# A change to a kernel

A Trainium2 kernel in raw Bass. Each change is traced through the code before it is run; then its result is given, and at the end why.

## The inputs

From the reference program:

~~~python
kernel_name = 'mk_decoder_preln_d1_seqx_r8_2b5367'
~~~

The reference program's inputs, by name, type and shape:

~~~text
x: float32 [16, 64, 512]
ctx_4096: float32 [16, 64, 512]
mask_1x1xSxS2_ff0: float32 [1, 1, 64, 64]
L0_xattn_Wq: float32 [4096, 512]
L0_xattn_Wk: float32 [1024, 512]
L0_xattn_Wv: float32 [1024, 512]
L0_xattn_Wo: float32 [512, 4096]
L0_xattn_q_norm_w: float32 [128]
L0_xattn_k_norm_w: float32 [128]
L0_ffn_gate_w: float32 [16, 512]
L0_ffn_bias: float32 [16]
L0_ffn_Wg: float32 [16, 256, 512]
L0_ffn_Wu: float32 [16, 256, 512]
L0_ffn_Wd: float32 [16, 512, 256]
L0_ffn_Sg: float32 [256, 512]
L0_ffn_Su: float32 [256, 512]
L0_ffn_Sd: float32 [512, 256]
~~~

## The kernel

This version passes the check below. Parts that the changes do not touch are left out, as marked.

~~~python
from contextlib import ExitStack
import concourse.bass as bass
from concourse import mybir
F32 = mybir.dt.float32
F16 = mybir.dt.float16
BF16 = mybir.dt.bfloat16
I32 = mybir.dt.int32
ALU = mybir.AluOpType
ACT = mybir.ActivationFunctionType
AX = mybir.AxisListType
P = 128
B, S, D = 16, 64, 512
T = B * S
NT = T // P
KC = D // P
H, G, HD = 32, 8, 128
HG = H // G
E, I = 16, 256
TOPK = 4
SHARED = E
IC = I // P
SW = 112
TS = 2 * SW
TILES = (T * TOPK + E * (TS - 1)) // TS
NS = 2 * TILES
NTK = NT * TOPK
NJT = -(-T // TS)
HI8 = 8
HROW = D + E
# ... lines 30 to 35 stand in the diff
BANK = 512
ACT_ROWS = range(1, 12, 2)
DVE_ROWS = [n for n in range(B) if n not in ACT_ROWS]
def rows_to(rows, n):
    return sum(m <= n for m in rows)
def ev(i, per, j):
    return i * per + (j + 1)
def decoder_kernel(nc, x_half, ctx_t, mask, wq, wkv, wo, qk_norm, gate_t, bias, wgu, wd, h_rows, out):
    with ExitStack() as ctx:
        def sb(name, shape, dt=F32):
            return ctx.enter_context(nc.sbuf_tensor(name, shape, dt))
        def sem(name):
            return ctx.enter_context(nc.semaphore(name))
        ps = ctx.enter_context(nc.psum_tensor("ps", [P, 8, BANK], F32))
        ident = sb("ident", [P, P])
        swap = sb("swap", [P, P])
        blockmask = sb("blockmask", [P, 32])
        ident16 = sb("ident16", [P, P], BF16)
        blockmask16 = sb("blockmask16", [P, 32], BF16)
        ones = sb("ones", [P, P], F16)
        eps_ln = sb("eps_ln", [P, 1])
        eps_q = sb("eps_q", [P, 1])
        mask_sb = sb("mask_sb", [P, S])
        norm_sb = sb("norm_sb", [P, 2])
        wqk = sb("wqk", [P, 1])
        gate_st = sb("gate_st", [P, KC, E])
        gate_hi = sb("gate_hi", [P, KC, E], F16)
        gate_lo = sb("gate_lo", [P, KC, E], F16)
        bias_sb = sb("bias_sb", [P, E])
        bnst = sb("bnst", [P, B, 2, 6])
        mv = sb("mv", [P, B, 2])
        msum = sb("msum", [P, B, 2])
        mtmp = sb("mtmp", [P, B])
        mean = sb("mean", [P, B])
        lnvar = sb("lnvar", [P, B])
        rstd = sb("rstd", [P, B])
        shift_ln = sb("shift_ln", [P, B])
        smx = sb("smx", [P, 4, 16])
# ... lines 74 to 106 left out
        wq_hi = sb("wq_hi", [P, KC, BANK], F16)
        wq_lo = sb("wq_lo", [P, KC, BANK], F16)
# ... lines 109 to 112 left out
        wo_hi = sb("wo_hi", [P, HG, D], F16)
        wo_lo = sb("wo_lo", [P, HG, D], F16)
# ... lines 115 to 132 left out
        wgu_hi, wgu_lo = (wo_hi, wq_hi), (wo_lo, wq_lo)
# ... lines 134 to 169 left out
        before = sb("before", [P, E, E])
# ... lines 171 to 217 left out
        ssq_q_ps, ssq_k_ps, pT_ps, pv_ps, o_ps = (
            sem("ssq_q_ps"), sem("ssq_k_ps"), sem("pT_ps"), sem("pv_ps"), sem("o_ps"))
        q_hi_done, sq32_done, sq_hi_done, sq_split, q_split = (
            sem("q_hi_done"), sem("sq32_done"), sem("sq_hi_done"), sem("sq_split"), sem("q_split"))
        scaled, masked, max_done, shifted, exp_done = (
            sem("scaled"), sem("masked"), sem("max_done"), sem("shifted"), sem("exp_done"))
        sum_done, inv_done, prob_done = sem("sum_done"), sem("inv_done"), sem("prob_done")
        pT_hi_done, pT_split, o_hi_done, o_split = (
            sem("pT_hi_done"), sem("pT_split"), sem("o_hi_done"), sem("o_split"))
        k32_done, ksq32_done, ksq_hi_done, ksq_split = (
            sem("k32_done"), sem("ksq32_done"), sem("ksq_hi_done"), sem("ksq_split"))
        v_hi_done, v_split, k_norm, k_hi_done, k_split = (
            sem("v_hi_done"), sem("v_split"), sem("k_norm"), sem("k_hi_done"), sem("k_split"))
        ln_q, rq_done, ln_k, rk_done, o_added = (
            sem("ln_q"), sem("rq_done"), sem("ln_k"), sem("rk_done"), sem("o_added"))
# ... lines 233 to 243 left out
        gathered = [sem(f"gathered{i}") for i in range(2)]
# ... lines 245 to 264 left out
        def _(sp):
            xh_d = x_half.rearrange("p (n l) -> p n l", n=B)
            for j in range(4):
                sp.dma_start(xh[:, 4 * j:4 * j + 4, :], xh_d[:, 4 * j:4 * j + 4, :]).then_inc(x_in[j], 16)
            sp.dma_start(ctx_st, ctx_t.rearrange("p (k t) -> p k t", k=KC)).then_inc(ctx_in, 16)
            sp.dma_start(wq_st[:, :, :], wq[0]).then_inc(wq_in, 16)
            sp.dma_start(wkv_st[:, :, :], wkv[0]).then_inc(wkv_in, 16)
            sp.dma_start(wo_st[:, :, :], wo[0]).then_inc(wo_in, 16)
            x_pairs = xh.rearrange("p (t b) l -> p t b l", b=2)
            sp.wait_ge(x1_done, 8)
            for half in range(2):
                for b in range(2):
                    sp.dma_start(x_res[b * S:(b + 1) * S, :, half * HALF:(half + 1) * HALF],
                                 x_pairs[half * S:(half + 1) * S, :, b, :]).then_inc(x1_moved, 16)
            with sp.Fori(1, G) as g:
                sp.wait_ge(wq_split, g * KC)
                sp.dma_start(wq_st[:, :, :], wq[g]).then_inc(wq_in, 16)
                sp.wait_ge(wkv_split, g * 2)
                sp.dma_start(wkv_st[:, :, :], wkv[g]).then_inc(wkv_in, 16)
                sp.wait_ge(wo_split, g * HG)
                sp.dma_start(wo_st[:, :, :], wo[g]).then_inc(wo_in, 16)
            sp.wait_ge(ssq_q_ps, G)
            sp.dma_start(wgu_st[0], wgu[SHARED]).then_inc(wgu_in[0], 16)
            sp.dma_start(wd_st[0], wd[SHARED]).then_inc(wd_in[0], 16)
            rows = h_rows.rearrange("(t p) d -> p t d", p=P)
            sp.wait_ge(h_done, NT)
            sp.dma_start(rows[:, :, 0:D], h_tok).then_inc(h_stored, 16)
            for i in range(2):
                sp.dma_start(out[T + i * SW:T + (i + 1) * SW, :], h_tok[0:SW, i, :]).then_inc(h_stored, 16)
            sp.wait_ge(cw_done, 1)
            sp.dma_start(rows[:, :, D:HROW], cw[:, :, :]).then_inc(h_stored, 16)
            def load_expert(n, par):
                e = sp.value_load(eid_int[0:1, bass.ds(n, 1)], min_val=0, max_val=E - 1)
                return (wgu[bass.ds(e, 1), :, :, :].rearrange("o p k n -> p (o k) n"),
                        wd[bass.ds(e, 1), :, :, :].rearrange("o p k n -> p (o k) n"))
            def load_gate_up(r, par, src):
                sp.wait_ge(wgu_split, (r - 1) * KC)
                sp.dma_start(wgu_st[par], src).then_inc(wgu_in[par], 16)
            def load_down(r, par, src):
                sp.wait_ge(wd_split, (r - 1) * IC)
                sp.dma_start(wd_st[par], src).then_inc(wd_in[par], 16)
            def load_round(r, par):
                gu_src, d_src = load_expert(r - 1, par)
                load_gate_up(r, par, gu_src)
                load_down(r, par, d_src)
            sp.wait_ge(eid_done, 1)
            first = load_expert(0, 1)
            sp.dma_start(wgu_st[1], first[0]).then_inc(wgu_in[1], 16)
# ... lines 313 to 321 stand in the diff
                if t == NT // 2:
                    sp.wait_ge(gathered[0], 64)
                    load_gate_up(4, 0, fourth[0])
                    load_down(3, 1, third[1])
                sp.wait_ge(d_added, t + 1)
                sp.dma_start(out[t * P:(t + 1) * P, :], x_res[:, t, :]).then_inc(stored, 16)
            load_down(4, 0, fourth[1])
            with sp.Fori(2, TILES // 2) as m:
                load_round(2 * m + 1, 1)
                load_round(2 * m + 2, 0)
            if TILES % 2:
                load_round(TILES, 1)
            sp.wait_ge(scattered, 2 * 16 * TILES)
        @block.gpsimd
        def _(pool):
            pool.memset(ident[:, :], 0.0).then_inc(zeroed, 1)
            pool.memset(swap[:, :], 0.0).then_inc(zeroed, 1)
            pool.memset(blockmask[:, :], 0.0).then_inc(zeroed, 1)
            pool.memset(ones[:, :], 1.0).then_inc(consts, 1)
            pool.memset(eps_ln[:, :], EPS).then_inc(consts, 1)
            pool.memset(eps_q[:, :], 4096.0 * HD * EPS).then_inc(consts, 1)
            pool.wait_ge(zeroed, 3)
            pool.affine_select(out=ident[:, :], in_=ident[:, :], compare_op=ALU.not_equal, fill=1.0,
                               base=0, pattern=[[-1, P]], channel_multiplier=1).then_inc(consts, 1)
            pool.affine_select(out=swap[:, 0:64], in_=swap[:, 0:64], compare_op=ALU.not_equal, fill=1.0,
                               base=-64, pattern=[[-1, 64]], channel_multiplier=1).then_inc(consts, 1)
            pool.affine_select(out=swap[:, 64:128], in_=swap[:, 64:128], compare_op=ALU.not_equal, fill=1.0,
                               base=0, pattern=[[-1, 64]], channel_multiplier=1).then_inc(consts, 1)
            for q in range(4):
                rows = slice(32 * q, 32 * q + 32)
                pool.wait_ge(consts, 6 + 2 * q)
                pool.affine_select(out=blockmask[rows, 0:16], in_=blockmask[rows, 0:16], compare_op=ALU.is_ge,
                                   fill=NEG, base=15, pattern=[[0, 16]], channel_multiplier=-1).then_inc(consts, 1)
                pool.wait_ge(consts, 7 + 2 * q)
                pool.affine_select(out=blockmask[rows, 16:32], in_=blockmask[rows, 16:32], compare_op=ALU.is_ge,
                                   fill=NEG, base=-16, pattern=[[0, 16]], channel_multiplier=1).then_inc(consts, 1)
            pool.wait_ge(consts, 14)
            iotas = [0]
# ... lines 360 to 390 left out
            for c in range(KC):
                pool.wait_ge(weights_scaled, 2 + c + 1)
                pool.tensor_tensor(wq_lo[:, c, :], wq_st[:, c, :], wq_hi[:, c, :], ALU.subtract).then_inc(wq_split, 1)
# ... lines 394 to 396 left out
            def mask_add(i, b):
                pool.wait_ge(scaled, ev(i, 4, b))
# ... lines 399 to 446 left out
            def gather(r, par, copies):
# ... lines 448 to 450 left out
                for h in range(2):
                    pool.indirect_dma_start(h_slot[par][0:SW, h, :], None, h_rows, bass.IndirectOffsetOnAxis(
                        ap=from_now[0:SW, par, h:h + 1], axis=0)).then_inc(gathered[par], 16)
# ... lines 454 to 492 left out
        def _(act):
# ... lines 494 to 517 left out
            def wq_chunk(c):
                act.activation(wq_hi[:, c, :], wq_st[:, c, :], ACT.Copy, scale=WS).then_inc(wq_hi_done, 1)
# ... lines 520 to 584 left out
            def heads_hi(i, t):
                act.wait_ge(pv_ps, ev(i, NT, t))
                act.activation(o_hi[:, :, t, :, :].rearrange("p h b s -> p b h s"),
                               ps[:, 0:2, 0:256].rearrange("p b (h s) -> p b h s", s=S),
                               ACT.Copy).then_inc(o_hi_done, 1)
# ... lines 590 to 595 left out
            def k_scale(p, th, bank):
                act.wait_ge(ssq_k_ps, ev(p, 2, th))
                act.activation(rk[:, th, :], ps[:, bank, :], ACT.Ln, scale=1.0 / (16 * HD),
                               bias=eps_ln[:, :]).then_inc(ln_k, 1)
                act.wait_ge(ln_k, ev(p, 2, th))
                act.activation(rk[:, th, :], rk[:, th, :], ACT.Exp, scale=-0.5).then_inc(rk_done, 1)
            def k_hi_part(p, th):
                act.wait_ge(k_norm, ev(p, 2, th))
                act.activation(k_hi[:, th * BANK:(th + 1) * BANK], k32[:, th, :], ACT.Copy).then_inc(k_hi_done, 1)
            def q_rms(p):
                act.wait_ge(ssq_q_ps, p + 1)
                act.activation(rq[:, :], ps[:, 3, 0:32], ACT.Ln, scale=WS * WS / 16, bias=eps_q[:, :]).then_inc(ln_q, 1)
                act.wait_ge(ln_q, p + 1)
                act.activation(rq[:, :], rq[:, :], ACT.Exp, scale=-0.5).then_inc(rq_done, 1)
            def v_hi_part(p, th, bank):
                act.wait_ge(v_ps, ev(p, 2, th))
                act.activation(v_hi[:, 4 * th:4 * th + 4, :], ps[:, bank, :].rearrange("p (t d) -> p t d", d=HD),
                               ACT.Copy).then_inc(v_hi_done, 1)
            def expert_weights_hi(r, par, c):
                if c == 0:
                    act.wait_ge(wgu_in[par], loaded(r, par))
                act.activation(wgu_hi[par][:, c, :], wgu_st[par][:, c, :], ACT.Copy, scale=WS).then_inc(wgu_hi_done, 1)
            def down_weights_hi(r, par, c):
                if c == 0:
                    act.wait_ge(wd_in[par], loaded(r, par))
                act.activation(wd_hi[par][:, c, :], wd_st[par][:, c, :], ACT.Copy, scale=WS).then_inc(wd_hi_done, 1)
            def out_weights_hi(i, c, hi):
                if c == 0:
                    act.wait_ge(wo_in, 16 * i + 16)
                act.activation(hi[:, c, :], wo_st[:, c, :], ACT.Copy, scale=WS).then_inc(wo_hi_done, 1)
            def iteration(i, att, proj, split):
                p = i + 1
                for k in range(8):
                    if proj:
                        q_parts(p, k)
                    if not att:
                        if k == 1:
                            k_scale(p, 1, 7)
                        if k in (3, 4):
# ... lines 635 to 652 stand in the diff
                    probs_hi(i, 1)
                    k_parts(p, 1)
                    heads_hi(i, 0)
                if proj:
                    q_rms(p)
                if att and proj:
                    k_scale(p, 0, 4)
                for t in range(NT if att or split else 0):
                    if att and t + 2 < NT:
                        probs_hi(i, t + 2)
                    if split and t < KC:
                        if t == 0:
                            act.wait_ge(wq_in, 16 * (i + 3))
                        wq_chunk(t)
                    if att and proj and not split and t < HG:
# ... lines 668 to 673 stand in the diff
                        down_weights_hi(0, 0, t - KC)
                    if att and t + 1 < NT:
                        heads_hi(i, t + 1)
                    if att and proj and t == 0:
                        k_scale(p, 1, 5)
                    if split and att and t >= 6:
                        v_hi_part(p, t - 6, t - 2)
                    if not proj and t >= 1:
                        third_norm(t - 1)
                    if not proj and t >= 3:
                        transposed_hi(NT, t - 3, 4 + (t - 3) % 2)
                if split:
                    act.wait_ge(wkv_in, 16 * (i + 3))
                    wkv_chunk(0)
                    wkv_chunk(1)
            def third_norm(t):
                ln_rstd(3 + t, slice(t, t + 1))
            k_parts(0, 0)
            k_parts(0, 1)
            ln_rstd(2, slice(0, B))
            normalise_rows(2, lambda n: h2[:, n, :], h2_act)
            for t in range(NT):
                transposed_hi(0, t, t % 4)
            v_hi_part(0, 0, 6)
            k_scale(0, 0, 7)
            iteration(-1, False, True, True)
            with act.Fori(0, G - 2) as i:
                iteration(i, True, True, True)
            iteration(G - 2, True, True, False)
            iteration(G - 1, True, False, False)
            third_norm(NT - 1)
            for t in range(NT - 3, NT):
                transposed_hi(NT, t, 4 + t % 2)
            act.wait_ge(logits, NT)
            act.activation(score[:, :, :], ps[:, 7, 0:NT * E].rearrange("p (t e) -> p t e", e=E), ACT.Exp,
                           scale=-1.0 / WS).then_inc(sig_exp, 1)
            def z_hi_part(u):
                act.wait_ge(z32_done, u + 1)
# ... lines 712 to 780 left out
        def _(dve):
# ... lines 782 to 822 left out
            def wq_lo_chunk(c):
                dve.scalar_tensor_tensor(wq_lo[:, c, :], wq_st[:, c, :], WS, wq_hi[:, c, :],
# ... lines 825 to 867 left out
            def v_lo_part(p, th, bank):
                dve.wait_ge(v_hi_done, ev(p, 2, th))
                dve.tensor_tensor(v_lo[:, 4 * th:4 * th + 4, :], ps[:, bank, :].rearrange("p (t d) -> p t d", d=HD),
                                  v_hi[:, 4 * th:4 * th + 4, :], ALU.subtract).then_inc(v_split, 1)
# ... lines 872 to 877 left out
            v_lo_part(0, 0, 6)
# ... lines 879 to 885 left out
            def scale_scores(i, b):
# ... lines 887 to 889 left out
                dve.tensor_tensor(prob[:, b, :].rearrange("p (g k) -> p g k", k=S),
                                  ps[:, b, :].rearrange("p (g k) -> p g k", k=S),
                                  rq[:, 8 * b:8 * b + 8].unsqueeze(2).to_broadcast([P, 8, S]),
                                  ALU.mult).then_inc(scaled, 1)
            def row_max(i, b):
                dve.wait_ge(masked, ev(i, 4, b))
                dve.tensor_reduce(rowmax[:, b, :], prob[:, b, :].rearrange("p (g k) -> p g k", k=S),
                                  AX.X, ALU.max).then_inc(max_done, 1)
            def normalise(i, b):
                t = prob[:, b, :].rearrange("p (g k) -> p g k", k=S)
                dve.wait_ge(exp_done, ev(i, 4, b))
                dve.tensor_reduce(rowsum[:, b, :], t, AX.X, ALU.add).then_inc(sum_done, 1)
                dve.wait_ge(sum_done, ev(i, 4, b))
                dve.reciprocal(rowinv[:, b, :], rowsum[:, b, :]).then_inc(inv_done, 1)
                dve.wait_ge(inv_done, ev(i, 4, b))
                dve.tensor_tensor(t, t, rowinv[:, b, :].unsqueeze(2).to_broadcast([P, 8, S]),
                                  ALU.mult).then_inc(prob_done, 1)
# ... lines 907 to 910 left out
            def heads_lo(i, t):
                dve.wait_ge(o_hi_done, ev(i, NT, t))
                dve.tensor_tensor(o_lo[:, :, t, :, :].rearrange("p h b s -> p b h s"),
                                  ps[:, 0:2, 0:256].rearrange("p b (h s) -> p b h s", s=S),
                                  o_hi[:, :, t, :, :].rearrange("p h b s -> p b h s"),
                                  ALU.subtract).then_inc(o_split, 1)
            def add_output(i, t):
                dve.wait_ge(o_ps, ev(i, NT, t))
                dve.scalar_tensor_tensor(x_res[:, t, :], ps[:, 2 + t % 2, :], 1.0 / (WS * WS), x_res[:, t, :],
                                         ALU.mult, ALU.add).then_inc(o_added, 1)
# ... lines 921 to 939 left out
            def third_stats(t):
                dve.wait_ge(o_added, ev(G - 1, NT, t))
                then(dve.bn_stats(bnst[:, t, 0, :], x_res[:, t, :]))
                then(dve.bn_aggr(mv[:, t, :], bnst[:, t, 0:1, :]))
                dve.tensor_copy(lnvar[:, t:t + 1], mv[:, t, 1:2]).then_inc(var_ready, 1)
            def third_norm(t):
                dve.wait_ge(rstd_ready, 3 + t)
                dve.tensor_scalar(h_tok[:, t, :], x_res[:, t, :], mv[:, t, 0:1], rstd[:, t:t + 1],
                                  ALU.subtract, ALU.mult).then_inc(h_done, 1)
            def out_weights_lo(i, c, hi, lo):
                dve.wait_ge(wo_hi_done, ev(i, HG, c))
                dve.scalar_tensor_tensor(lo[:, c, :], wo_st[:, c, :], WS, hi[:, c, :],
                                         ALU.mult, ALU.subtract).then_inc(wo_split, 1)
            def iteration(i, att, proj, split):
                p = i + 1
                if att and proj:
                    for b in range(4):
                        scale_scores(i, b)
                for k in range(8 if proj else 0):
                    if att and k < 2:
                        row_max(i, 2 * k)
                        row_max(i, 2 * k + 1)
                    q_lo_part(p, k)
                    if not att:
                        if k in (1, 2):
                            key_norm(p, k - 1)
                        if k in (4, 5):
                            key_lo(p, k - 4)
                        if k == 7:
                            v_lo_part(p, 1, 7)
                    if att and 2 <= k < 6:
                        normalise(i, k - 2)
                    if att and k >= 4:
                        out_weights_lo(i, k - 4, wo_hi, wo_lo)
                if not proj:
                    scale_scores(i, 0)
                    scale_scores(i, 1)
                    row_max(i, 0)
                    scale_scores(i, 2)
                    row_max(i, 1)
# ... lines 980 to 999 stand in the diff
                    if att and t + 2 < NT:
                        probs_lo(i, t + 2)
                    if not proj and t == 0:
                        normalise(i, 3)
                    if att and proj and t in (1, 2):
                        key_norm(p, t - 1)
                    if split and 2 <= t < 2 + KC:
                        dve.wait_ge(wq_hi_done, ev(i + 2, KC, t - 2))
                        wq_lo_chunk(t - 2)
                    if att and proj and not split and 2 <= t < 2 + HG:
                        out_weights_lo(G - 1, t - 2, wq_hi, wq_lo)
                    if att and proj and t in (5, 6):
                        key_lo(p, t - 5)
                    if not proj and 1 <= t < 1 + KC:
                        expert_weights_lo(0, 0, t - 1)
                    if not proj and 1 + KC <= t < 1 + KC + IC:
                        down_weights_lo(0, 0, t - 1 - KC)
                    if att and t + 1 < NT:
                        heads_lo(i, t + 1)
                    if att and split and t >= 6:
                        v_lo_part(p, t - 6, t - 2)
                    if not proj and t >= 2:
# ... lines 1022 to 1028 stand in the diff
                        dve.wait_ge(wkv_hi_done, ev(i + 2, 2, c))
                        wkv_lo_chunk(c)
            iteration(-1, False, True, True)
            dve.wait_ge(x1_moved, 64)
            with dve.Fori(0, G - 2) as i:
                iteration(i, True, True, True)
            iteration(G - 2, True, True, False)
            iteration(G - 1, True, False, False)
            third_stats(NT - 1)
            third_norm(NT - 2)
            transposed_lo(NT, NT - 3, 4 + (NT - 3) % 2)
            third_norm(NT - 1)
            transposed_lo(NT, NT - 2, 4 + (NT - 2) % 2)
            transposed_lo(NT, NT - 1, 4 + (NT - 1) % 2)
            def shared_z(u):
                dve.wait_ge(silu_done, u + 1)
                if u >= 2:
                    dve.wait_ge(z_split, u - 1)
                dve.scalar_tensor_tensor(z32[:, u % 2, :], ps[:, 2 * (u % 3) + 1, :], 1.0 / WS, silu[:, u % 2, :],
                                         ALU.mult, ALU.mult).then_inc(z32_done, 1)
            dve.wait_ge(sig_exp, 1)
            then(dve.tensor_scalar(score[:, :, :], score[:, :, :], 1.0, None, ALU.add))
            then(dve.reciprocal(score[:, :, :], score[:, :, :]))
            then(dve.tensor_tensor(score[:, :, :], score[:, :, :],
                                   bias_sb[:, :].unsqueeze(1).to_broadcast([P, NT, E]), ALU.add))
            for t in range(NT):
                last = dve.max(top8[:, t, :], score[:, t, :])
            then(last)
            then(dve.memset(top8[:, :, TOPK:8], -NEG))
            for t in range(NT):
                last = dve.match_replace(left[:, t, :], top8[:, t, :], score[:, t, :], NEG)
            then(last)
            dve.tensor_tensor(sel[:, :, :], left[:, :, :], score[:, :, :], ALU.not_equal).then_inc(sel_done, 1)
            shared_z(0)
            then(dve.tensor_reduce(wsum[:, :], top8[:, :, 0:TOPK], AX.X, ALU.add))
            then(dve.tensor_scalar(wsum[:, :], wsum[:, :], 1e-20, WS, ALU.add, ALU.mult))
            dve.wait_ge(sel_done, 1)
            dve.tensor_tensor(cw[:, :, :], sel[:, :, :], score[:, :, :], ALU.mult)
# ... lines 1067 to 1139 left out
            def slot_weights(r, par):
                dve.wait_ge(gathered[par], slots_read(r, par))
# ... lines 1142 to 1155 left out
                    slots_lo(r + 1, 1 - par)
                    slot_weights(r + 1, 1 - par)
                if more and n > 1:
                    expert_weights_lo(r + 1, 1 - par, 0)
                    expert_weights_lo(r + 1, 1 - par, 1)
                gated_up(r, n, 0)
                if more and n > 1:
                    expert_weights_lo(r + 1, 1 - par, 2)
                    expert_weights_lo(r + 1, 1 - par, 3)
                gated_up(r, n, 1)
                for c in range(IC):
                    down_weights_lo(r, par, c)
                if more:
                    slot_weights_sum(r + 1, 1 - par, n + 1)
            slot_weights(1, 1)
            slots_lo(1, 1)
            slot_weights_sum(1, 1, 1)
            shared_add(NT - 1)
            rounds(dve, step)
        @block.tensor
        def _(pe):
            def product(dst, terms, chunks):
                n = len(terms) * len(chunks)
                m = 0
                for c in chunks:
                    for lhsT, rhs in terms:
                        last = pe.matmul(dst, lhsT(c), rhs(c), start=(m == 0), stop=(m == n - 1))
                        m += 1
                return last
            def parts(lhs_hi, lhs_lo, rhs_hi, rhs_lo):
                return [(lhs_hi, rhs_hi), (lhs_hi, rhs_lo), (lhs_lo, rhs_hi)]
            pe.wait_ge(consts, 14)
            pe.wait_ge(masks16, 2)
            def keep_clock(n):
                for _ in range(n):
                    pe.matmul(ps[:, 4, :].rearrange("p (j m) -> p j m", m=32), ident16[:, :],
                              blockmask16[:, :].unsqueeze(1).to_broadcast([P, 16, 32]), start=True, stop=True)
            keep_clock(12)
# ... lines 1194 to 1200 stand in the diff
                b = 2 * jh + half
                rows = slice(half * S, half * S + S)
                def add_mask(start, stop):
                    return pe.matmul(ps[:, b, :].rearrange("p (j m) -> p j m", m=32), ident16[:, :],
                                     blockmask16[:, :].unsqueeze(1).to_broadcast([P, 16, 32]), start=start, stop=stop)
                add_mask(start=True, stop=False)
                for j in range(16):
                    for k in range(4):
                        l0 = LG * (16 * jh + j) + 2 * k
                        q2 = hq[rows, l0:l0 + 2, :].rearrange("p l n -> p (l n)")
                        pe.matmul(ps[32 * k:32 * k + 32, b, 32 * j:32 * j + 32], q2, q2, start=False, stop=False)
                add_mask(start=False, stop=True).then_inc(gram, 1)
            def first_transposes(t):
                if t >= 4:
                    pe.wait_ge(qT1_done, t - 3)
                for j in range(4):
                    l0 = LG * (4 * t + j)
                    last = pe.transpose(ps[:, 4 + t % 4, j * P:(j + 1) * P],
                                        hq[:, l0:l0 + LG, :].rearrange("p l n -> p (l n)"), ident[:, :])
                last.then_inc(qT1_ps, 1)
# ... lines 1221 to 1232 stand in the diff
                if jh == 1:
                    pe.wait_ge(s1_shift, 4)
                for u in range(4):
                    for half in range(2):
                        for j in range(4 * u, 4 * u + 4):
                            last = pe.matmul(ps[half * S:half * S + S, 4 * (1 - jh) + u, (j % 4) * P:(j % 4 + 1) * P],
                                             qT1[:, 16 * jh + j, half * S:half * S + S],
                                             p1_diag[2 * jh + half][:, j, :], start=True, stop=True)
                    last.then_inc(msg, 1)
            def transpose_rows(t):
                pe.wait_ge(h2_dve, rows_to(DVE_ROWS, 2 * t + 1))
                pe.wait_ge(h2_act, rows_to(ACT_ROWS, 2 * t + 1))
                if t >= 4:
                    pe.wait_ge(hT_split, t - 3)
                cols = ps[:, t % 4, :].rearrange("p (h k b c) -> p k b h c", h=2, k=2, b=2)
                for b in range(2):
                    for k in range(2):
                        last = pe.transpose(cols[:, k, b, :, :], h2[:, 2 * t + b, k * P:(k + 1) * P], ident[:, :])
                last.then_inc(hT_ps, 1)
            def transpose_tokens(t, bank):
                pe.wait_ge(h_done, t + 1)
                if t >= 2:
                    pe.wait_ge(hT_split, NT + t - 1)
                for c in range(KC):
                    last = pe.transpose(ps[:, bank, c * P:(c + 1) * P], h_tok[:, t, c * P:(c + 1) * P], ident[:, :])
                last.then_inc(hT_ps, 1)
            def scores(i, b):
                if b == 0:
                    pe.wait_ge(q_split, 8 * i + 8)
                    pe.wait_ge(k_split, 2 * i + 2)
                for t in range(2):
                    for m in range(2):
                        for r in range(2):
                            n = 2 * (2 * b + t) + r
                            col = ((t * 2 + m) * 2 + r) * S
                            last = product(
                                ps[:, b, col:col + S],
                                parts(lambda _: q_hi[:, m, n, :, :].rearrange("p h s -> p (h s)"),
# ... lines 1271 to 1274 left out
            def project_q(p, u):
# ... lines 1276 to 1282 left out
                product(ps[:, 4 + u % 2, :],
                        parts(lambda c: wq_hi[:, c, heads], lambda c: wq_lo[:, c, heads],
# ... lines 1285 to 1294 left out
            def project_v(p, th, bank, tiles=range(4)):
                for t in range(4 * th + tiles[0], 4 * th + tiles[-1] + 1):
                    rows = slice(t * P, (t + 1) * P)
                    last = product(ps[:, bank, (t % 4) * HD:(t % 4 + 1) * HD],
                                   parts(lambda c: ctx_hi[:, c, rows], lambda c: ctx_lo[:, c, rows],
                                         lambda c: wkv_hi[:, c, HD:2 * HD], lambda c: wkv_lo[:, c, HD:2 * HD]),
                                   range(KC))
                if tiles[-1] == 3:
                    last.then_inc(v_ps, 1)
# ... lines 1304 to 1312 left out
                                                 ones[:, 0:1], start=(n == 0), stop=(n == 1))
                last.then_inc(ssq_q_ps, 1)
            def sum_k_squares(p, th, bank):
                pe.wait_ge(ksq_split, ev(p, 2, th))
                pe.matmul(ps[:, bank, :], ones[:, :], ksq_hi[:, th, :], start=True, stop=False)
                pe.matmul(ps[:, bank, :], ones[:, :], ksq_lo[:, th, :], start=False, stop=True).then_inc(ssq_k_ps, 1)
            def transpose_probs(i, t):
                b = t // 2
                if t % 2 == 0:
                    pe.wait_ge(prob_done, ev(i, 4, b))
                if t >= 2:
                    pe.wait_ge(pT_split, ev(i, NT, t - 2))
                for m in range(2):
                    col = ((t % 2) * 2 + m) * P
                    last = pe.transpose(ps[:, 6 + t % 2, m * P:(m + 1) * P], prob[:, b, col:col + P], ident[:, :])
                last.then_inc(pT_ps, 1)
            def heads_out(i, t):
                pe.wait_ge(pT_split, ev(i, NT, t))
                if t == 0:
                    pe.wait_ge(scaled, 4 * i + 4)
                else:
                    pe.wait_ge(o_split, ev(i, NT, t - 1))
                for n, (v, pt) in enumerate(((v_hi, pT_hi), (v_hi, pT_lo), (v_lo, pT_hi))):
                    for r in range(2):
                        rows = slice(r * S, (r + 1) * S)
                        last = pe.matmul(ps[:, r, 0:256], v[rows, t, :], pt[rows, t, :],
                                         start=(n == 0), stop=(n == 2))
                last.then_inc(pv_ps, 1)
            def output(i, t, hi, lo):
                pe.wait_ge(o_split, ev(i, NT, t))
                if t == 0:
                    pe.wait_ge(wo_split, HG * i + HG)
                if t >= 2:
                    pe.wait_ge(o_added, ev(i, NT, t - 2))
                product(ps[:, 2 + t % 2, :],
                        parts(lambda h: o_hi[:, h, t, :, :].rearrange("p b s -> p (b s)"),
                              lambda h: o_lo[:, h, t, :, :].rearrange("p b s -> p (b s)"),
                              lambda h: hi[:, h, :], lambda h: lo[:, h, :]),
# ... lines 1351 to 1360 stand in the diff
                if proj:
                    for u in range(8):
                        if u < 2:
                            if att:
                                pe.wait_ge(v_split, ev(i, 2, u))
                            else:
                                pe.wait_ge(hT_split, 4 * u + 4)
                        project_q(p, u)
                        if not att and u == 0:
                            pe.wait_ge(ln_k, 1)
                            sum_k_squares(p, 1, 7)
                    if att:
                        for th in range(2):
                            pe.wait_ge(q_split, ev(p, 8, 6 + th))
                            project_k(p, th)
                    else:
                        pe.wait_ge(ln_k, 2)
# ... lines 1378 to 1391 stand in the diff
                    if proj:
                        sum_q_squares(p)
                    for t in range(NT):
                        if t + 2 < NT:
                            transpose_probs(i, t + 2)
                        if t + 1 < NT:
                            heads_out(i, t + 1)
                        if proj and values and t >= 6:
                            pe.wait_ge(ln_k, ev(p, 2, t - 6))
                            project_v(p, t - 6, t - 2)
                        if not proj and t >= 3:
# ... lines 1403 to 1409 stand in the diff
            for th in range(2):
                pe.wait_ge(x1_done, th + 1)
                project_k(0, th)
            pe.wait_ge(x1_done, 3)
            project_v(0, 0, 6, range(3))
            pe.wait_ge(stats1, 2)
            pe.matmul(ps[:, 0, 0:2 * B], swap[:, :], mv[:, :, :].rearrange("p n s -> p (n s)"),
                      start=True, stop=True).then_inc(swapped, 1)
            project_v(0, 0, 6, range(3, 4))
            pe.wait_ge(var_ready, 2)
            sum_k_squares(0, 0, 7)
            for t in range(NT):
                transpose_rows(t)
            iteration(-1, False, True)
            iteration(0, True, True, first=True)
            with pe.Fori(1, G - 2) as i:
                iteration(i, True, True)
            iteration(G - 2, True, True, values=False)
            iteration(G - 1, True, False)
            transpose_tokens(NT - 3, 4 + (NT - 3) % 2)
            def shared_unit(u):
                if u == 0:
                    pe.wait_ge(wgu_split, KC)
                    pe.wait_ge(hT_split, NT + 4)
                if u == 2:
                    pe.wait_ge(hT_split, 2 * NT)
                if u == 1:
                    pe.wait_ge(o_added, NT * G)
                if u == 3:
                    pe.wait_ge(z32_done, 1)
                c, th = u % 2, u // 2
                cols = slice(th * BANK, (th + 1) * BANK)
                for gu in range(2):
                    w = slice(gu * I + c * P, gu * I + (c + 1) * P)
                    last = product(ps[:, 2 * (u % 3) + gu, :],
                                   parts(lambda k: wgu_hi[0][:, k, w], lambda k: wgu_lo[0][:, k, w],
                                         lambda k: hT_hi[:, k, cols], lambda k: hT_lo[:, k, cols]), range(KC))
                last.then_inc(gu_ps, 1)
# ... lines 1448 to 1492 left out
            def transpose_slots(r, par, n):
                pe.wait_ge(gathered[par], slots_read(r, par))
# ... lines 1495 to 1580 left out
~~~

## The check

Each version is built for the chip and then run in the instruction-level simulator with its race detector on. The run must end, and the outputs must be finite and agree with the reference within bounds. A version can fail by a data race, a semaphore race, a deadlock, NaN or inf, wrong values, a read of memory that it has not written, or a refusal by the build. The simulator fills memory that was never written with NaN and refuses most reads of bytes that still belong to an earlier tile.

## Change 1, to the kernel above

~~~diff
--- before.py
+++ after.py
@@ -30,6 +30,7 @@
 EPS = 1e-5
 WS = 64.0
 NEG = -1e30
+LATE = 2
 HALF = D // 2
 LG = 8
 NJ = HALF // LG
@@ -313,9 +314,9 @@
             second, third = load_expert(1, 0), load_expert(2, 1)
             sp.wait_ge(gathered[1], 32)
             load_gate_up(2, 0, second[0])
+            sp.wait_ge(gathered[1], 64)
             sp.dma_start(wd_st[1], first[1]).then_inc(wd_in[1], 16)
             load_down(2, 0, second[1])
-            sp.wait_ge(gathered[1], 64)
             load_gate_up(3, 1, third[0])
             fourth = load_expert(3, 0)
             for t in range(NT):
@@ -635,18 +636,18 @@
                             k_hi_part(p, k - 3)
                         if k == 7:
                             v_hi_part(p, 1, 7)
-                    if att and not proj and k == 3:
-                        heads_hi(i, 0)
                     if att and 1 <= k < 5:
                         soft_exp(i, k - 1)
                     if att and proj and k >= 4:
                         out_weights_hi(i, k - 4, wo_hi)
                     if att and not proj and k == 2:
                         v_hi_part(i, 0, 4)
+                        v_hi_part(i, 1, 5)
+                    if att and not proj and k == 3:
                         probs_hi(i, 0)
                         probs_hi(i, 1)
-                    if att and not proj and k == 3:
-                        v_hi_part(i, 1, 5)
+                    if att and not proj and k == 4:
+                        heads_hi(i, 0)
                 if att and proj:
                     k_parts(p, 0)
                     probs_hi(i, 0)
@@ -668,6 +669,8 @@
                         out_weights_hi(G - 1, t, wq_hi)
                     if att and proj and t in (3, 4):
                         k_hi_part(p, t - 3)
+                    if not proj and t == 0:
+                        act.wait_ge(o_ps, NT * i)
                     if not proj and t < KC:
                         expert_weights_hi(0, 0, t)
                     if not proj and KC <= t < KC + IC:
@@ -980,20 +983,22 @@
                     scale_scores(i, 3)
                     normalise(i, 0)
                     v_lo_part(i, 0, 4)
+                    row_max(i, 2)
+                    normalise(i, 1)
+                    v_lo_part(i, 1, 5)
+                    add_output(i - 1, NT - 2)
                     probs_lo(i, 0)
                     probs_lo(i, 1)
-                    row_max(i, 2)
-                    normalise(i, 1)
-                    heads_lo(i, 0)
                     row_max(i, 3)
                     normalise(i, 2)
-                    v_lo_part(i, 1, 5)
+                    add_output(i - 1, NT - 1)
+                    heads_lo(i, 0)
                 elif att:
                     probs_lo(i, 0)
                     probs_lo(i, 1)
                     heads_lo(i, 0)
                 for t in range(NT if att or split else 0):
-                    if att and t >= 1:
+                    if att and 1 <= t <= (NT if split or not proj else NT - LATE):
                         add_output(i, t - 1)
                         if not proj:
                             third_stats(t - 1)
@@ -1022,7 +1027,7 @@
                         third_norm(t - 2)
                     if not proj and t >= 3:
                         transposed_lo(NT, t - 3, 4 + (t - 3) % 2)
-                if att:
+                if att and (split or not proj):
                     add_output(i, NT - 1)
                 if split:
                     for c in range(2):
@@ -1194,7 +1199,7 @@
             pe.wait_ge(stats1, 1)
             pe.matmul(ps[:, 7, 0:2 * B], swap[:, :], mv[:, :, :].rearrange("p n s -> p (n s)"),
                       start=True, stop=True).then_inc(swapped, 1)
-            keep_clock(24)
+            keep_clock(27)
             pe.wait_ge(h1_dve, len(DVE_ROWS))
             pe.wait_ge(h1_act, len(ACT_ROWS))
             def gram_bank(jh, half):
@@ -1221,12 +1226,12 @@
             gram_bank(0, 0)
             gram_bank(0, 1)
             pe.wait_ge(var_ready, 1)
-            gram_bank(1, 0)
             for t in range(4):
                 first_transposes(t)
-            gram_bank(1, 1)
+            gram_bank(1, 0)
             for t in range(4, 8):
                 first_transposes(t)
+            gram_bank(1, 1)
             pe.wait_ge(qT1_done, 8)
             for jh in range(2):
                 pe.wait_ge(diag_done, 8 * jh + 8)
@@ -1351,10 +1356,14 @@
                         range(HG)).then_inc(o_ps, 1)
             def iteration(i, att, proj, first=False, values=True):
                 p = i + 1
+                if att and not proj:
+                    pe.wait_ge(ln_k, ev(i, 2, 1))
+                    project_v(i, 0, 4)
+                    pe.wait_ge(o_split, i * NT)
                 if att:
                     for b in range(4):
                         if not first and b >= 2:
-                            pe.wait_ge(o_added, i * NT + (b - 3))
+                            pe.wait_ge(o_added, i * NT + (b - 3) - (0 if proj else LATE))
                         if first and b == 3:
                             pe.wait_ge(ln_q, 1)
                         scores(i, b)
@@ -1378,14 +1387,17 @@
                         project_v(p, 1, 7)
                         sum_q_squares(p)
                 if att and not proj:
-                    pe.wait_ge(ln_k, ev(i, 2, 1))
-                    for th in range(2):
-                        project_v(i, th, 4 + th)
+                    project_v(i, 1, 5)
+                    pe.wait_ge(scaled, 4 * i + 3)
+                    output(i - 1, NT - 2, wo_hi, wo_lo)
                 if first:
                     pe.wait_ge(v_split, 2)
                 if att:
                     transpose_probs(i, 0)
                     transpose_probs(i, 1)
+                    if not proj:
+                        pe.wait_ge(scaled, 4 * i + 4)
+                        output(i - 1, NT - 1, wo_hi, wo_lo)
                     if proj:
                         sum_k_squares(p, 0, 4)
                     heads_out(i, 0)
@@ -1403,7 +1415,10 @@
                             transpose_tokens(t - 3, 4 + (t - 3) % 2)
                         if proj and t == 1:
                             pe.wait_ge(ln_q, p + 1)
-                        output(i, t, *((wo_hi, wo_lo) if proj else (wq_hi, wq_lo)))
+                        if not proj and t < 2:
+                            pe.wait_ge(o_added, ev(i - 1, NT, NT - LATE + t))
+                        if values or t < NT - LATE:
+                            output(i, t, *((wo_hi, wo_lo) if proj else (wq_hi, wq_lo)))
                         if proj and t == 0:
                             sum_k_squares(p, 1, 5)
             pe.wait_ge(ctx_split, KC)
~~~

### Trace

**Step 1. Hunks in order.**
- `LATE = 2`: a new constant.
- SP: `sp.wait_ge(gathered[1], 64)` moves ahead of the first `wd_st[1]` load.
- ACT, last attention iteration (i = G-1 = 7): `v_hi_part` 0 and 1 at k=2, `probs_hi` 0 and 1 at k=3, `heads_hi(i, 0)` at k=4. A new `act.wait_ge(o_ps, NT * i)` precedes `expert_weights_hi` at t=0.
- DVE: the last two `add_output` of iteration 6 move into iteration 7; `row_max`, `normalise`, `v_lo_part`, `probs_lo` and `heads_lo` are reordered.
- PE: `keep_clock(27)`, PSUM bank 4. `gram_bank(1, 0)` and `(1, 1)` (banks 2, 3) go after the first four and the last four `first_transposes` (banks 4–7).
- PE: `project_v(i, 0, 4)` moves before the scores of iteration 7. `output(6, 6)` and `output(6, 7)` (banks 2, 3, from `wo_hi`, `wo_lo`) move into iteration 7. Waits on `o_split`, `o_added` and `scaled` change.

**Step 2. Are outputs and adds of iteration 6 counted alike?** PE: `values=False` occurs only at i=6, and `t < NT - LATE` leaves t=0..5. DVE at i=6 has split False and proj True, so `1 <= t <= 6` adds 0..5, and the trailing add is skipped. Both reach 6*8+6 = 54. In iteration 7 PE issues 6 and 7, and DVE adds 6 and 7, giving 56; then 8 more give 64, which `shared_unit(1)` awaits as `NT * G`. In iterations 0..5 split is True and values defaults to True, so all eight stay. The counts agree.

**Step 3. Scores into banks 2 and 3.** For i=7, `o_added` must reach 56+(2-3)-2 = 53 for b=2 and 54 for b=3. The 53rd add is t=4, which reads bank 2; the 54th is t=5, bank 3. Those are the last readers. Asking for 55 would have hung, since adds 55 and 56 come after the scores; the subtraction of `LATE` avoids it.

**Step 4. Banks 0 and 1.** `output(6, 7)` used to carry the `o_split` wait of 56 ahead of the scores. Does removing it expose `heads_lo(6, 7)`, which reads banks 0 and 1? The new `pe.wait_ge(o_split, i * NT)` is 56 and stands before `scores(7, 0)`. `heads_lo` itself waits for `o_hi_done`, so the ACT read is covered too.

**Step 5. The late outputs.** `output(6, 6)` starts bank 2 after `scaled` >= 31, so `scale_scores(7, 2)` has read it. `output(6, 7)` starts bank 3 after `scaled` >= 32. Inside `output`, t=6 waits `o_added` 53 and t=7 waits 54, both already met. `output(7, 0)` reuses bank 2 after `ev(6, 8, 6)` = 55, the add of t=6; `output(7, 1)` reuses bank 3 after 56. From t=2 the waits are 57 and on. No PSUM overlap is left here.

**Step 6. Source operands kept alive longer.** `o_hi` and `o_lo` rows 6 and 7 are rewritten by `heads_hi(7, 6)` and later. `heads_hi` waits on `pv_ps` of a `heads_out` behind both late outputs in PE order, and the Trainium skill says that matmuls complete in program order. DVE passed `o_ps` >= 56 in `add_output(6, 7)` before any `heads_lo(7, ·)`.

`wo_hi` is `wgu_hi[0]`, which `expert_weights_hi(0, 0, 0)` overwrites. The new wait is `o_ps` >= 56, exactly the completion of `output(6, 7)`. `wo_lo` is written by DVE from t=1, after `add_output(6, 7)`. The weights of group 7 live in `wq_hi` and `wq_lo`, so nothing else refills `wo_hi` in between.

**Step 7. The early `project_v(7, 0, 4)`.** Bank 4 last held `sum_k_squares(7, 0, 4)`, read by the Ln of `k_scale`; the wait `ln_k` >= 16 covers th=0 and th=1, so bank 5 is covered as well. `v_hi` and `v_lo` are rewritten only after `v_ps` of a product issued after `heads_out(6, 7)`, their last reader. `v_ps` goes to 15, then 16, as `v_hi_part` asks. Later `transpose_tokens(0, 4)` waits for `h_done`, whose DVE increment follows both `v_lo_part`.

**Step 8. Deadlock in iteration 7?** The DVE order is scale 0, scale 1, max 0, scale 2, max 1, scale 3, normalise 0, v_lo 0, max 2, normalise 1, v_lo 1, add 6, probs_lo 0 and 1, max 3, normalise 2, add 7, heads_lo 0. The ACT order is exp 0, exp 1, v_hi 0 and 1, exp 2, probs_hi 0 and 1, exp 3, heads_hi 0.
- v_lo 0 and v_lo 1 need v_hi 0 and 1. ACT reaches them after exp 0 and 1, which need only max 0 and 1. PE issues `project_v(7, 1, 5)` right after the scores.
- exp 2 needs max 2, which lies behind v_lo 0 only.
- add 6 needs `output(6, 6)`, which needs scale 2.
- probs_lo 0 needs probs_hi 0, behind exp 2, and `transpose_probs(7, 0)`, which needs normalise 0.
- exp 3 needs max 3, behind probs_lo 1, whose probs_hi precedes exp 3 on ACT.
- add 7 needs `output(6, 7)`, behind the two transposes and `scaled` 32.
- heads_lo 0 needs heads_hi 0, after exp 3; `heads_out(7, 0)` needs `pT_split` of 0.

No cycle. In the loop, PE waits 55 and 56 for adds that DVE issues before `heads_lo(7, 0)`. ACT's `o_ps` wait at t=0 follows `heads_hi(7, 0)`, already behind `output(6, 7)`. The Pool lines between `max_done` and `exp_done` are left out, but their inputs keep their relative order.

**Step 9. `x_res` on DVE.** `add_output(6, 6)` and `add_output(7, 6)` update the same rows. The second needs `output(7, 6)`, which waits for `o_added` 61, after 55. That round trip through PE supplies the completion wait the skill asks of a same-engine read after write. `third_stats(t)` waits for its own add.

**Step 10. Gram and transposes.** Banks 2 and 3 and banks 4–7 are disjoint. `var_ready` still precedes every transpose, so the swap result in bank 7 has been read. Can a consumer need gram 4 before copying transpose 0? PE waits `qT1_done` 1 before transpose 4, and `gram_bank(1, 1)` now follows transpose 7, so such a consumer would hang. The consumers' order is in lines left out; nothing printed shows that order. Gram 3 precedes transpose 4, so a wait for 3 is harmless. `keep_clock(27)` only rewrites bank 4 before anything reads it.

**Step 11. SP.** The wait for 64 was already in this queue, a few instructions later. Moving it ahead of `wd_st[1]` hangs only if the gather needs round 1's down weights or the loads of round 2. The printed `gather` needs `h_rows` and `from_now`; its preceding lines are left out. `wgu_st[1]` is already issued, and the load order on each semaphore stays the same.

**Step 12. Weighing.** All altered counts (53, 54, 55, 56, 31, 32) match their writers and readers, and every dropped wait has a replacement. The riskiest new access is ACT overwriting `wo_hi` while a late `output` could still read it; `act.wait_ge(o_ps, NT * i)` closes it. What remains is the unseen consumer order in step 10, a possible hang. The forecast is a pass.

Verdict before the run: it passes the check (chance of passing: 84 in 100).

### Result

The version passed the check.

## Why change 1 passed

A near version failed with a data race:

~~~text
PsumBankConflict: PSUM bank conflict (core 0): PE WRITE(ps) and the earlier DVE READ(ps) both use PSUM bank 0, partitions 0-31, and nothing orders them: the earlier instruction is DVE instruction #648 and engine PE is only synchronized with DVE instructions through #647.
Prior Instruction I-2467 : DVE TensorTensor wait:S[o_hi_done]>=56 out=[dt.float16@reg_b_set+4992:[[8192, 128], [64, 2], [1024, 4], [1, 64]]] in=[dt.float32@ps_set:[[4096, 128], [512, 2], [1, 256]], dt.float16@reg_b_set+896:[[8192, 128], [64, 2], [1024, 4], [1, 64]]] op=AluOpType.subtract  update:S[o_split]++1
[cut]
~~~

From that version to this one:

~~~diff
--- before.py
+++ after.py
@@ -1357,4 +1357,8 @@
             def iteration(i, att, proj, first=False, values=True):
                 p = i + 1
+                if att and not proj:
+                    pe.wait_ge(ln_k, ev(i, 2, 1))
+                    project_v(i, 0, 4)
+                    pe.wait_ge(o_split, i * NT)
                 if att:
                     for b in range(4):
@@ -1384,7 +1388,5 @@
                         sum_q_squares(p)
                 if att and not proj:
-                    pe.wait_ge(ln_k, ev(i, 2, 1))
-                    for th in range(2):
-                        project_v(i, th, 4 + th)
+                    project_v(i, 1, 5)
                     pe.wait_ge(scaled, 4 * i + 3)
                     output(i - 1, NT - 2, wo_hi, wo_lo)
~~~

Iteration 6 used to end with `output(6, 7)`, whose `pe.wait_ge(o_split, ev(i, NT, t))` asks for 56. That wait stood ahead of iteration 7's scores and kept them behind `heads_lo(6, 7)`, which reads `ps[:, 0:2, 0:256]`. The change moves the late output behind the scores. The replacement is `pe.wait_ge(o_split, i * NT)`, 7 * 8 = 56, before `scores(7, 0)` writes bank 0.

The near version lacks that line. Its message names a DVE subtract waiting on `o_hi_done` >= 56 and incrementing `o_split`: `heads_lo(6, 7)`, DVE #648. The PE write of bank 0 is only synchronized through #647; it is likely the first matmul of `scores(7, 0)`. #647 is likely the tail of `key_lo(7, 1)`, issued just before in t = 6 and awaited through `k_split` (its body is not printed).

The rule comes from the message and the PSUM skill page: two engines on one bank and quadrant need an ordering. The page says that the chip does not arbitrate; it raises an error, and colliding reads return mostly wrong data. No chip run is shown.

The rest of the diff moves the `ln_k` wait and `project_v(i, 0, 4)` ahead of the scores; `project_v` uses banks 4 and 5 here, and that wait, on an ACT increment, does not cover `heads_lo(6, 7)`.

The trace in hindsight. The forecast was right. Step 4 decided it: it names the `o_split` wait of 56 that left with `output(6, 7)`, the read by `heads_lo(6, 7)`, and the line that replaces it. The near version's message confirms that pair.

Step 8 is false in "which lies behind v_lo 0 only": `row_max(i, 2)` also follows `normalise(i, 0)`, which waits for `exp_done` 29. ACT issues that exp before exp 2, so there is still no cycle.

Steps 8, 10 and 11 rested partly on left-out lines: the Pool work between max and exp, the consumers of the gram banks, and the start of `gather`. The pass settles that none of them hangs in the simulator.

To carry over. When an instruction is moved past other writers on its queue, list the waits it carried and check that each bank those writers reuse still has its last reader awaited, with the count worked out.
